# A change to a kernel

A Trainium2 kernel in Tile. Each change is traced through the code before it is run; then its result is given, and at the end why.

## The reference

~~~python
import numpy as np
import jax
import jax.numpy as jnp
def _softmax(x, axis=-1):
    return jax.nn.softmax(x, axis=axis)
def _gelu(x):
    return jax.nn.gelu(x, approximate=True)
def _silu(x):
    return jax.nn.silu(x)
def _sigmoid(x):
    return jax.nn.sigmoid(x)
def _layernorm(x, axis=-1, eps=1e-5):
    m = jnp.mean(x, axis=axis, keepdims=True)
    v = jnp.var(x, axis=axis, keepdims=True)
    return (x - m) / jnp.sqrt(v + eps)
def _scatter_add(tgt, idx, src, axis=0):
    return tgt.at[idx].add(src)
def _segment_sum(src, seg, n):
    return jax.ops.segment_sum(src, seg, n)
kernel_name = 'mk_adj_resnorm_d1_adj_512_9267eb'
def setup_inputs(seed: int = 0):
    np.random.seed(seed)
    _w = jnp.asarray
    def _rec_inputs():
        import jax
        import jax.numpy as jnp
        _gk = jax.random.key(seed)
        x = -0.0002928 + 1 * jax.random.normal(jax.random.fold_in(_gk, 1), (16, 1024, 512), jnp.float32)
        _w = (1.0 + jnp.arange(1024, dtype=jnp.float32)) ** -0.5
        _w = _w / _w.mean()
        _pij = jnp.clip(0.00390625 * _w[:, None] * _w[None, :], 0.0, 1.0)
        _a = jax.random.uniform(jax.random.fold_in(_gk, 2), (1024, 1024)) < _pij
        _af = _a.astype(jnp.float32)
        adj = _af
        return x, adj
    x, adj = _rec_inputs()
    def _L0_gnn_setup():
        import jax, jax.numpy as jnp
        import numpy as np
        B, N, D, H = (4, 2048, 512, 8)
        HD = D // H
        key = jax.random.key(seed)
        ks = jax.random.split(key, 10)
        x = jax.random.normal(ks[0], (B, N, D), dtype=jnp.float32)
        adj = (jax.random.uniform(ks[1], (N, N)) < 0.1).astype(jnp.float32)
        s = 1.0 / np.sqrt(D)
        Wq = jax.random.normal(ks[2], (D, D), dtype=jnp.float32) * s
        Wk = jax.random.normal(ks[3], (D, D), dtype=jnp.float32) * s
        Wv = jax.random.normal(ks[4], (D, D), dtype=jnp.float32) * s
        Wo = jax.random.normal(ks[5], (D, D), dtype=jnp.float32) * s
        bq = jnp.zeros((D,), jnp.float32)
        bk = jnp.zeros((D,), jnp.float32)
        bv = jnp.zeros((D,), jnp.float32)
        bo = jnp.zeros((D,), jnp.float32)
        return {'x': x, 'adj': adj, 'Wq': Wq, 'bq': bq, 'Wk': Wk, 'bk': bk, 'Wv': Wv, 'bv': bv, 'Wo': Wo, 'bo': bo}
    _L0_gnn_all = _L0_gnn_setup()
    _L0_gnn_in = {k: v for k, v in _L0_gnn_all.items() if k in ('Wq', 'bq', 'Wk', 'bk', 'Wv', 'bv', 'Wo', 'bo', )}
    del _L0_gnn_all
    return {
        "x": x,
        "adj": adj,
        "L0_gnn_Wq": _L0_gnn_in["Wq"],
        "L0_gnn_bq": _L0_gnn_in["bq"],
        "L0_gnn_Wk": _L0_gnn_in["Wk"],
        "L0_gnn_bk": _L0_gnn_in["bk"],
        "L0_gnn_Wv": _L0_gnn_in["Wv"],
        "L0_gnn_bv": _L0_gnn_in["bv"],
        "L0_gnn_Wo": _L0_gnn_in["Wo"],
        "L0_gnn_bo": _L0_gnn_in["bo"],
    }
def reference(x, adj, L0_gnn_Wq, L0_gnn_bq, L0_gnn_Wk, L0_gnn_bk, L0_gnn_Wv, L0_gnn_bv, L0_gnn_Wo, L0_gnn_bo):
    import jax
    import jax.numpy as jnp
    def _L0_gnn_ref(x, adj, Wq, bq, Wk, bk, Wv, bv, Wo, bo):
        import jax, jax.numpy as jnp
        import numpy as np
        B, N, D, H = (4, 2048, 512, 8)
        HD = D // H
        b, n, d = x.shape
        q = (x @ Wq + bq).reshape(b, n, H, HD)
        k = (x @ Wk + bk).reshape(b, n, H, HD)
        v = (x @ Wv + bv).reshape(b, n, H, HD)
        scores = jnp.einsum('bqhd,bkhd->bhqk', q, k) / jnp.sqrt(jnp.float32(HD))
        scores = scores + (1.0 - adj)[None, None, :, :] * -1000000000.0
        attn = jax.nn.softmax(scores, axis=-1)
        out = jnp.einsum('bhqk,bkhd->bqhd', attn, v).reshape(b, n, d)
        return out @ Wo + bo
    x = _layernorm(x + _L0_gnn_ref(x, adj, L0_gnn_Wq, L0_gnn_bq, L0_gnn_Wk, L0_gnn_bk, L0_gnn_Wv, L0_gnn_bv, L0_gnn_Wo, L0_gnn_bo), axis=-1)
    return x
~~~

## The kernel

This version passes the check below.

~~~python
from contextlib import ExitStack
import concourse.bass as bass
import concourse.tile as tile
from concourse import mybir
from concourse.bass import ds, ts
from concourse._compat import with_exitstack
F32 = mybir.dt.float32
F32R = mybir.dt.float32r
AF = mybir.ActivationFunctionType
OP = mybir.AluOpType
HEADS = 8
EPS = 1e-5
NEG = 1e9
@with_exitstack
def kernel_body(
    ctx: ExitStack,
    tc: tile.TileContext,
    x: bass.AP,
    xt: bass.AP,
    adj: bass.AP,
    wqk: bass.AP,
    bq: bass.AP,
    bk: bass.AP,
    wv: bass.AP,
    bv: bass.AP,
    wo: bass.AP,
    bo: bass.AP,
    out: bass.AP,
):
    nc = tc.nc
    B, N, D = x.shape
    P = 128
    HD = D // HEADS
    NC = D // P
    NT = N // P
    HALF = N // 2
    QT = HALF // P
    G = P // 32
    SCALE = 1.0 / HD ** 0.5
    assert N == 1024 and D == 512 and HD == 64
    const = ctx.enter_context(tc.tile_pool(name="const", bufs=1))
    work = ctx.enter_context(tc.tile_pool(name="work", bufs=1))
    small = ctx.enter_context(tc.tile_pool(name="small", bufs=8))
    psum = ctx.enter_context(tc.tile_pool(name="psum", bufs=1, space=bass.MemoryType.PSUM))
    load = nc.gpsimd.dma_start
    LO, HI = slice(0, HD), slice(HD, P)
    def bank(name):
        return psum.tile([P, HALF], F32, tag="bank", name=name, bufs=2)
    XT, V, Q, K1, K2, OT, T, F, AV, WQK = {}, {}, {}, {}, {}, {}, {}, {}, {}, {}
    def load_xt(b, n):
        XT[b, n] = work.tile([P, NC, HALF], F32, tag="xT", name=f"xT_{b}_{n}", bufs=2)
        load(XT[b, n], xt[b].rearrange("(c p) n -> p c n", p=P)[:, :, ts(n, HALF)])
    def load_wqk(b, h):
        WQK[b, h] = work.tile([P, NC, P], F32, tag="wqk", name=f"wqk_{b}_{h}", bufs=2)
        load(WQK[b, h], wqk[h].rearrange("c p e -> p c e"))
    load_wqk(0, 0)
    load_xt(0, 0)
    load_xt(0, 1)
    bias_qk = const.tile([P, HEADS], F32, name="bias_qk")
    bias_v = const.tile([P, HEADS], F32, name="bias_v")
    with nc.allow_non_contiguous_dma(reason="biases by partition"):
        for rows, dst, src in ((LO, bias_qk, bq), (HI, bias_qk, bk), (LO, bias_v, bv), (HI, bias_v, bv)):
            nc.sync.dma_start(dst[rows, :], src.rearrange("(h p) -> p h", p=HD))
    bo_bc = const.tile([P, D], F32, name="bo_bc")
    nc.sync.dma_start(bo_bc, bass.AP(tensor=bo.tensor, offset=bo.offset, ap=[[0, P], [1, D]]))
    neg_half = const.tile([P, 1], F32, name="neg_half")
    nc.gpsimd.memset(neg_half, -0.5)
    mask = []
    for t in range(NT):
        m = const.tile([P, N], F32, name=f"mask{t}")
        nc.sync.dma_start(m, adj[ts(t, P), :])
        nc.gpsimd.tensor_scalar(m, m, -1.0, NEG / SCALE, op0=OP.add, op1=OP.mult)
        mask.append(m)
    w_v = const.tile([P, NC, D], F32, name="w_v")
    load(w_v, wv.rearrange("(c p) e -> p c e", p=P))
    w_o = const.tile([P, NC, D], F32, name="w_o")
    load(w_o, wo.rearrange("(c p) e -> p c e", p=P))
    def project_qk(b, h, n):
        if n == 0:
            K1[b, h] = work.tile([P, N], F32R, tag="k1", name=f"k1_{b}_{h}", bufs=2)
            K2[b, h] = work.tile([P, N], F32R, tag="k2", name=f"k2_{b}_{h}", bufs=2)
        Q[b, h, n] = work.tile([P, HALF], F32R, tag="q", name=f"q_{b}_{h}_{n}", bufs=3)
        q, k1, k2 = Q[b, h, n], K1[b, h], K2[b, h]
        p = bank(f"pqk_{b}_{h}_{n}")
        for c in range(NC):
            nc.tensor.matmul(p, WQK[b, h][:, c, :], XT[b, n][:, c, :],
                             start=(c == 0), stop=(c == NC - 1))
        bias = bias_qk[:, h:h + 1]
        for rows, hi, lo in ((LO, q[LO, :], q[HI, :]),
                             (HI, k2[HI, ts(n, HALF)], k1[HI, ts(n, HALF)])):
            nc.scalar.activation(hi, p[rows, :], AF.Identity, bias=bias[rows, :])
            nc.vector.scalar_tensor_tensor(
                lo, p[rows, :], bias[rows, :], hi.bitcast(F32), op0=OP.add, op1=OP.subtract)
        if n == 1:
            nc.sync.dma_start(k1[LO, :].bitcast(F32), k2[HI, :].bitcast(F32))
            nc.sync.dma_start(k2[LO, :].bitcast(F32), k1[HI, :].bitcast(F32))
            if h + 1 < HEADS:
                load_wqk(b, h + 1)
            elif b + 1 < B:
                load_wqk(b + 1, 0)
    def project_v(b, half, t):
        if t == 0:
            for c in (2 * half, 2 * half + 1):
                V[b, c] = work.tile([P, NT, P], F32, tag="v", name=f"v_{b}_{c}", bufs=3)
        p = bank(f"pv_{b}_{half}_{t}")
        for j in range(2):
            for c in range(NC):
                nc.tensor.matmul(p[:, ts(j, 2 * P)], XT[b, t // QT][:, c, ts(t % QT + j, P)], w_v[:, c, ts(half, 2 * P)],
                                 start=(c == 0), stop=(c == NC - 1))
        for s in range(2):
            nc.scalar.copy(V[b, 2 * half + s][:, t:t + 2, :], p.rearrange("p (j s e) -> p s j e", j=2, s=2)[:, s])
    def front(u, i):
        b, h, half = u
        if i == 0:
            T[u] = work.tile([P, NT, G, QT, 32], F32, tag="t", name=f"t_{b}_{h}_{half}", bufs=2)
        rows = Q[b, h, half][:, ts(i, P)]
        sc = psum.tile([P, N], F32, tag="sc", name=f"sc_{b}_{h}_{half}_{i}", bufs=2)
        for s, k in enumerate((K1[b, h], K2[b, h])):
            for n in range(2):
                nc.tensor.matmul(sc[:, ts(n, HALF)], rows, k[:, ts(n, HALF)], start=(s == 0), stop=(s == 1))
        e = work.tile([P, N], F32, tag="prob", name=f"e_{b}_{h}_{half}_{i}", bufs=3)
        st = small.tile([P, 3], F32, name="st")
        nc.vector.tensor_tensor_reduce(
            out=e, in0=sc, in1=mask[half * QT + i],
            scale=-SCALE, scalar=3.0e38, op0=OP.add, op1=OP.min, accum_out=st[:, 0:1])
        nc.scalar.activation(e, e, AF.Exp, bias=st[:, 0:1], scale=-1.0, accum_out=st[:, 1:2])
        nc.vector.reciprocal(st[:, 2:3], st[:, 1:2])
        nc.scalar.mul(e, e, st[:, 2:3])
        nc.vector.transpose(T[u][:, :, :, i, :].rearrange("p k c j -> p (k c) j"),
                            e.rearrange("p (b k) -> p b k", k=32))
    def exchange(u):
        b, h, half = u
        F[u] = work.tile([P, NT, G, P], F32, tag="f", name=f"f_{b}_{h}_{half}", bufs=2)
        src = T.pop(u).rearrange("p k c t j -> p k c (t j)")
        for a in range(G):
            for c in range(G):
                nc.sync.dma_start(F[u][ts(c, 32), :, a, :], src[ts(a, 32), :, c, :])
    def back(u, i):
        b, h, half = u
        if i == 0:
            AV[u] = psum.tile([P, HALF // 2], F32, tag="av", name=f"av_{b}_{h}_{half}", bufs=2)
        av, f = AV[u], F[u].rearrange("p k a q -> p k (a q)")
        for kt in (2 * i, 2 * i + 1):
            for s in range(2):
                nc.tensor.matmul(
                    av[ts(s, HD), :], V[b, h // 2][:, kt, ts(h % 2, HD)], f[:, kt, ts(s, HALF // 2)],
                    start=(kt == 0), stop=(kt == NT - 1))
        if i == QT - 1:
            if h % 2 == 0:
                OT[b, h // 2, half] = work.tile([P, HALF], F32, tag="oT", name=f"oT_{b}_{h // 2}_{half}", bufs=10)
            o = OT[b, h // 2, half].rearrange("p (t a j) -> p a t j", a=G, j=32)
            for s in range(2):
                nc.scalar.activation(
                    o[ts(h % 2, HD), ts(s, G // 2)],
                    av[ts(s, HD), :].rearrange("p (a t j) -> p a t j", t=QT, j=32),
                    AF.Identity, bias=bias_v[ts(s, HD), h:h + 1])
    def finish(b, t):
        y = work.tile([P, D], F32, tag="x", name=f"x_{b}_{t}", bufs=2)
        load(y, x[b, ts(t, P), :])
        nc.gpsimd.tensor_tensor(y, y, bo_bc, op=OP.add)
        p = bank(f"po_{b}_{t}")
        for c in range(NC):
            nc.tensor.matmul(p, OT[b, c, t // QT][:, ts(t % QT, P)], w_o[:, c, :],
                             start=(c == 0), stop=(c == NC - 1))
        nc.vector.tensor_tensor(y, p, y, op=OP.add)
        stats = small.tile([P, nc.vector.BN_STATS_DIM], F32, name="stats")
        mv = small.tile([P, nc.vector.BN_AGGR_DIM], F32, name="mv")
        nc.vector.bn_stats(stats, y)
        nc.vector.bn_aggr(mv, stats)
        rstd = small.tile([P, 1], F32, name="rstd")
        nc.vector.tensor_scalar(rstd, mv[:, 1:2], EPS, None, op0=OP.add)
        nc.gpsimd.tensor_tensor(rstd, rstd, neg_half, op=OP.pow)
        nc.vector.tensor_scalar(y, y, mv[:, 0:1], rstd, op0=OP.subtract, op1=OP.mult)
        load(out[b, ts(t, P), :], y)
    def fillers(b, k):
        h, n = k // 2 + 1, k % 2
        nb, h = (b, h) if h < HEADS else (b + 1, 0)
        fs = []
        if nb < B:
            fs.append(lambda: project_qk(nb, h, n))
        if 2 <= k < 6 and b > 0:
            fs.append(lambda: finish(b - 1, k - 2))
        elif 6 <= k < 10:
            fs.append(lambda: project_v(b, 1, 2 * (k - 6)))
        elif 10 <= k < 14 and b > 0:
            fs.append(lambda: finish(b - 1, k - 6))
        elif k >= 14 and b + 1 < B:
            fs.append(lambda: project_v(b + 1, 0, 2 * (k - 14)))
        elif k < 2:
            fs.append(lambda: project_v(b, 0, 2 * (k + 2)))
        if 12 <= k < 14 and b + 1 < B:
            fs.append(lambda: load_xt(b + 1, k - 12))
        return fs
    for n in range(2):
        project_qk(0, 0, n)
    for t in range(0, QT, 2):
        project_v(0, 0, t)
    units = [(b, h, half) for b in range(B) for h in range(HEADS) for half in range(2)]
    LAG = 2
    for s in range(len(units) + LAG):
        todo = []
        if s < len(units):
            todo = fillers(units[s][0], s % 16)
        for i in range(QT):
            if s < len(units):
                front(units[s], i)
            for f in todo[i // 2::2] if i % 2 == 0 else ():
                f()
            if s >= LAG:
                back(units[s - LAG], i)
        if s < len(units):
            exchange(units[s])
    for t in range(NT):
        finish(B - 1, t)
_INS = ['x', 'xt', 'adj', 'wqk', 'L0_gnn_bq', 'L0_gnn_bk', 'L0_gnn_Wv', 'L0_gnn_bv', 'L0_gnn_Wo', 'L0_gnn_bo']
_OUTS = [((16, 1024, 512), 'float32')]
def kernel(**inputs):
    import numpy as _np
    import concourse.bacc as _bacc
    import concourse.tile as _tile
    from concourse import mybir as _mybir
    from concourse.bass_utils import run_bass_kernel_spmd as _run
    inputs = {k: _np.asarray(v) for k, v in inputs.items()}
    inputs['xt'] = inputs['x'].transpose(0, 2, 1)
    by_head = [inputs[n].reshape(4, 128, 8, 64).transpose(2, 0, 1, 3) for n in ('L0_gnn_Wq', 'L0_gnn_Wk')]
    inputs['wqk'] = _np.concatenate(by_head, axis=3)
    nc = _bacc.Bacc("TRN2", target_bir_lowering=False, num_devices=1)
    arrays, args = {}, []
    for name in _INS:
        a = _np.ascontiguousarray(inputs[name])
        arrays[f"in_{name}_dram"] = a
        args.append(nc.dram_tensor(f"in_{name}_dram", a.shape, _mybir.dt.from_np(a.dtype), kind="ExternalInput").ap())
    for i, (shape, dtype) in enumerate(_OUTS):
        dt = _mybir.dt.from_np(_np.dtype(dtype))
        args.append(nc.dram_tensor(f"out_{i}_dram", shape, dt, kind="ExternalOutput").ap())
    with _tile.TileContext(nc, schedule_with_timeline_sim=True) as tc:
        kernel_body(tc, *args)
    r = _run(nc, [arrays], core_ids=[0])
    got = tuple(r.results[0][f"out_{i}_dram"] for i in range(len(_OUTS)))
    return got[0]
~~~

## The check

Each version is built for the chip and then run in the instruction-level simulator with its race detector on. The run must end, and the outputs must be finite and agree with the reference within bounds. A version can fail by a data race, a semaphore race, a deadlock, NaN or inf, wrong values, a read of memory that it has not written, or a refusal by the build. The simulator fills memory that was never written with NaN and refuses most reads of bytes that still belong to an earlier tile. Tile gives a tile its slot at its first write; tiles of one tag take their slots in the order in which the code first writes them, while other ready work may be reordered; a deadlock over slots is found when the kernel is built.

## Change 1, to the kernel above

~~~diff
--- before.py
+++ after.py
@@ -138,22 +138,22 @@
     def back(u, i):
         b, h, half = u
         if i == 0:
-            AV[u] = psum.tile([P, HALF // 2], F32, tag="av", name=f"av_{b}_{h}_{half}", bufs=2)
+            AV[u] = psum.tile([P, HALF], F32, tag="av", name=f"av_{b}_{h}_{half}", bufs=2)
         av, f = AV[u], F[u].rearrange("p k a q -> p k (a q)")
-        for kt in (2 * i, 2 * i + 1):
-            for s in range(2):
-                nc.tensor.matmul(
-                    av[ts(s, HD), :], V[b, h // 2][:, kt, ts(h % 2, HD)], f[:, kt, ts(s, HALF // 2)],
-                    start=(kt == 0), stop=(kt == NT - 1))
+        for s in range(2):
+            nc.tensor.matmul(av[ts(s, HD), :], V[b, h // 2][:, 2 * i + s, ts(h % 2, HD)], f[:, 2 * i + s, :],
+                             start=(i == 0), stop=(i == QT - 1))
         if i == QT - 1:
             if h % 2 == 0:
                 OT[b, h // 2, half] = work.tile([P, HALF], F32, tag="oT", name=f"oT_{b}_{h // 2}_{half}", bufs=10)
+            odd = work.tile([HD, HALF], F32, tag="odd", name=f"odd_{b}_{h}_{half}", bufs=1)
+            nc.scalar.activation(odd, av[HI, :], AF.Identity, bias=bias_v[HI, h:h + 1])
             o = OT[b, h // 2, half].rearrange("p (t a j) -> p a t j", a=G, j=32)
             for s in range(2):
-                nc.scalar.activation(
-                    o[ts(h % 2, HD), ts(s, G // 2)],
-                    av[ts(s, HD), :].rearrange("p (a t j) -> p a t j", t=QT, j=32),
-                    AF.Identity, bias=bias_v[ts(s, HD), h:h + 1])
+                q = ts(s, HALF // 2)
+                nc.vector.tensor_tensor(OT[b, h // 2, half][ts(h % 2, HD), :],
+                    av[LO, :], odd, op=OP.add)
+                break
     def finish(b, t):
         y = work.tile([P, D], F32, tag="x", name=f"x_{b}_{t}", bufs=2)
         load(y, x[b, ts(t, P), :])
~~~

### Trace

1. The diff in order.
 - The `av` tile grows from `[P, HALF // 2]` to `[P, HALF]`, which is 1 KiB to 2 KiB per partition under PSUM tag "av" with bufs=2.
 - The two loops over `kt` and `s` become one loop over `s`. Row half `s` now takes `kt = 2 * i + s`, and the moving operand is all 512 columns of `f[:, kt, :]`. The flags become `i == 0` and `i == QT - 1`.
 - A new SBUF tile `odd`, `[HD, HALF]`, has tag "odd" and bufs=1. It is written by `nc.scalar.activation` from `av[HI, :]` with `bias_v[HI, h:h + 1]`.
 - The two ScalarE writes into the view `o` are replaced by one VectorE add of `av[LO, :]` and `odd` into `OT[b, h // 2, half][ts(h % 2, HD), :]`. The names `o` and `q` remain unused, and `break` ends the loop after its first trip.

2. PSUM space. Tag "bank" has 2 buffers of 512 fp32, which is 2 banks. Tag "sc" has 2 buffers of 1024 fp32, which is 4 banks. Tag "av" has 2 buffers of 512 fp32, which is 2 banks. The total is 8 banks, the whole of PSUM. The old `av` was already padded to one bank each, so the count does not move. Each output of 512 fp32 stays within one bank.

3. SBUF space, in bytes per partition.
 - Const: masks 8 × 4096 = 32768, `w_v` 8192, `w_o` 8192, `bo_bc` 2048, which gives 51200. Three small tiles at 32 give 96.
 - Work: xT 16384, wqk 4096, k1 8192, k2 8192, q 6144, v 12288, t 32768, prob 12288, f 32768, oT 20480, x 4096, which gives 157696. `odd` adds 2048, making 159744.
 - Small: four tags × 8 × 32 = 1024.
 - The total is 51200 + 96 + 159744 + 1024 = 212064. The Trainium skill's SBUF page puts the usable size at about 208 KiB, or 212992. About 928 bytes remain, so the tile fits, narrowly.

4. Accumulation flags. Do two groups opened in one bank clear each other?
 - At i=0, s=0 takes kt=0 into partitions 0-63 with start, and s=1 takes kt=1 into partitions 64-127 with start.
 - At i=1 the tiles are kt=2 and 3; at i=3 they are kt=6 and 7 with stop.
 - The Trainium skill's PSUM page says a clearing matmul affects the bank on the 32-partition quadrants it writes. Rows 0-63 are quadrants 0 and 1, and rows 64-127 are quadrants 2 and 3. Neither group clears the other.
 - Each half sums four key tiles, and together all eight are covered once. The old flags at kt == 0 and kt == NT - 1 become the per-half first and last, which matches.

5. Operands of the new ScalarE instruction. The input is PSUM partitions 64-127, and the bias is `bias_v[HI, h:h + 1]`, written by the `(HI, bias_v, bv)` DMA. The output is `odd` on 64 partitions, fp32, 512 columns. ScalarE may read PSUM and write SBUF. The bias enters only through `odd`, while `av[LO, :]` carries none, so the sum holds the bias exactly once.

6. Operands of the new VectorE add. One input is PSUM `av[LO, :]`, `[64, 512]`, and the other is SBUF `odd`, `[64, 512]`. Only one tensor input lies in PSUM, and only one in SBUF, so the two-PSUM-input fault and the two-SBUF-quadrant hang do not apply. The output is SBUF rows 0-63 for even h and 64-127 for odd h.

7. Ordering and slots. The add reads `odd`, so it follows the ScalarE read of `av[HI, :]`. The ScalarE read touches the bytes of the last kt=7 matmul, and the add touches those of kt=6; Tile tracks both. `odd` has one slot: the next unit's activation waits for this unit's add, and that add depends only on its own `av` and `odd`. The wait always points to an earlier unit, so no cycle forms. The `av` slot is released after the add, as it was after the activations. Both pair heads still write their own 64 rows of OT, so `finish` reads no unwritten byte.

8. Column order. Does a column of `av` mean the same query as a column of OT?
 - `nc.vector.transpose` acts on 32×32 blocks: T at partition 32a+r, indices (k, c, i, j), holds `e` for query 32a+j of tile i and key 128k + 32c + r.
 - `exchange` copies `src[ts(a, 32), :, c, :]` to `F[u][ts(c, 32), :, a, :]`, whose last axis is (t j). So F's column is 128a + 32t + j, while the query within the half is 128t + 32a + j.
 - The old code wrote through `o = ....rearrange("p (t a j) -> p a t j", a=G, j=32)` with the source viewed as (a t j). That is the reordering.
 - The new add writes `OT[b, h // 2, half][ts(h % 2, HD), :]` flat, and `o` is never used. Thus OT column 128a + 32t + j receives that same F column.

9. Numbers for step 8. F column 0 (a=0, t=0, j=0) is query 0 and lands right. F column 32 (a=0, t=1, j=0) is query 128 and lands in OT column 32, where query 32 belongs. F column 256 (a=2, t=0) is query 64, stored at 256. The last, 511 (a=3, t=3, j=31), is query 511 and is right. Only blocks with a == t, 4 of 16, hold their own query.

10. Could a later line undo it? `finish` takes `OT[b, c, t // QT][:, ts(t % QT, P)]` as stationary, so output row m is column 128·(t % QT) + m. The row is added to `y`, loaded from `x[b, ts(t, P), :]` in plain query order, and stored to `out[b, ts(t, P), :]` in the same order. Nothing there permutes a and t. Twelve of every sixteen 32-row blocks therefore combine x of one query with the attention of another.

11. Size of the error. The adjacency keeps roughly four keys per row on average, so the attention output is a weighted mean of few value vectors with entries near unit size, and it differs strongly between queries. After `w_o` and the layer norm, rows in three quarters of the output move by a sizeable fraction of one. All values stay finite.

12. Weighing. Space, flags, operands and slots close, the SBUF total only narrowly. The dropped (a t) reordering is certain on every schedule and raises no error earlier. The forecast is a run that ends with finite but wrong outputs.

Verdict before the run: it gives wrong values (chance of passing: 3 in 100).

### Result

The version gave wrong values.

~~~text
output 0 (16, 1024, 512): relative error 6.830e-01 (under 2e-2 is asked for); farthest at (13, 446, 126): 2.8642966747283936 for -1.9615224599838257
~~~

## Trying a fix

Step 8 found this fault: the add bypasses `o`. The message's worst element, row 446 of batch 13, is t=3, a=1, j=30, a block with a != t; 6.830e-01 is the resulting error over all rows. Writing through `o` again, with both inputs viewed as (a t j), supplies the order.

~~~diff
--- before.py
+++ after.py
@@ -150,9 +150,8 @@
             nc.scalar.activation(odd, av[HI, :], AF.Identity, bias=bias_v[HI, h:h + 1])
             o = OT[b, h // 2, half].rearrange("p (t a j) -> p a t j", a=G, j=32)
-            for s in range(2):
-                q = ts(s, HALF // 2)
-                nc.vector.tensor_tensor(OT[b, h // 2, half][ts(h % 2, HD), :],
-                    av[LO, :], odd, op=OP.add)
-                break
+            nc.vector.tensor_tensor(
+                o[ts(h % 2, HD)],
+                av[LO, :].rearrange("p (a t j) -> p a t j", t=QT, j=32),
+                odd.rearrange("p (a t j) -> p a t j", t=QT, j=32), op=OP.add)
     def finish(b, t):
         y = work.tile([P, D], F32, tag="x", name=f"x_{b}_{t}", bufs=2)
~~~

Column 128a + 32t + j of `av` and `odd` now lands in OT column 128t + 32a + j, the query that `finish` expects. No tile, flag or slot changes, so the SBUF total stays at 212064 bytes. The new risk is the add's access pattern: three free dimensions of 4, 4 and 32, which the removed ScalarE writes also used, with 2, 4 and 32. The two key halves cover all eight tiles, so no second error is expected. Chance of passing: 94 in 100.

The patched version passed the check.

The run confirms that writing through `o`, with both inputs viewed as (a t j), brings the output within the bound, and that the build accepts the add's three free dimensions. The patched version was not run on a chip. The patch cures the fault and gives up nothing of the change: the split over key tiles, `odd` and the VectorE add stay. This add is the one place that writes OT, so no other place needs mending.

## Why change 1 failed

The rule, from the code: the (a, t) interchange that `exchange` leaves in F's columns must be undone before `finish` uses the rows, because `finish` reads OT in plain query order. In this kernel the write of OT is the step that does it. The arithmetic is independent of schedule and checker, so a chip would give wrong values too (not run).

The trace in hindsight. The forecast of wrong values was right, and steps 8 and 10 decided it. The first result shows that the build accepted the space and operands and that the run ended without a race report. Step 7 says that the add "depends only on its own `av` and `odd`". For even h the add also first writes an "oT" tile, whose slot can wait for an earlier batch's `finish`. That wait also points backward, so the conclusion holds, and the patched version ended without a deadlock. Its pass also bears out the flags and the split of the key tiles in step 4, which the wrong values had left open. It does not test the single bias of step 5, because `bv` is all zeros in these inputs; that point rests on the code.

To carry over. When a change replaces a write that went through a rearranged view, check that the permutation it applied is still applied somewhere before the data reaches a reader that relies on it; a view left built but unused, like `o` here, is one sign to look for.
